# A change to a kernel

A Trainium2 kernel in raw Bass. Each change is traced through the code before it is run; then its result is given, and at the end why.

## The inputs

The reference program's inputs, by name, type and shape:

~~~text
x: float32 [4, 256, 128]
itok_B_0_15: int32 [4]
itok_B_6_14: int32 [4]
L0_cond_down_W: float32 [32, 128]
L0_cond_down_b: float32 [32]
L0_cond_up_W: float32 [128, 32]
L0_cond_up_b: float32 [128]
L0_cond_expert_W: float32 [16, 32, 32]
L0_cond_expert_b: float32 [16, 32]
L0_cond_domain_emb: float32 [16, 32]
L0_cond_ln_gamma: float32 [128]
L0_cond_ln_beta: float32 [128]
L1_cond_ln_g: float32 [128]
L1_cond_ln_b: float32 [128]
L1_cond_subj_emb: float32 [32, 64]
L1_cond_hyp_w1: float32 [64, 128]
L1_cond_hyp_b1: float32 [128]
L1_cond_hyp_w2: float32 [128, 128]
L1_cond_hyp_b2: float32 [128]
L1_cond_sty_w1: float32 [128, 64]
L1_cond_sty_b1: float32 [64]
L1_cond_sty_w2: float32 [64, 256]
L1_cond_sty_b2: float32 [256]
L1_cond_router_w: float32 [128, 8]
L1_cond_exp_w1: float32 [8, 128, 512]
L1_cond_exp_b1: float32 [8, 512]
L1_cond_exp_w2: float32 [8, 512, 128]
L1_cond_exp_b2: float32 [8, 128]
~~~

## The kernel

This version passes the check below. Parts that the changes do not touch are left out, as marked.

~~~python
from contextlib import ExitStack
import numpy as np
import concourse.bass as bass
from concourse import mybir
F32 = mybir.dt.float32
F32R = mybir.dt.float32r
I32 = mybir.dt.int32
ALU = mybir.AluOpType
ACT = mybir.ActivationFunctionType
AX = mybir.AxisListType.X
P = 128
B, S, D = 4, 256, 128
N = B * S
T = S // P
J = B * T
HALVES = 2
HN = N // HALVES
HB = B // HALVES
HJ = J // HALVES
A, DOMAINS = 32, 16
E, FF = 8, 512
FC = FF // P
SUBJ, SE, SH, SC = 32, 64, 128, 64
UNITS = HALVES * FC
RING = 4
LEAD = 3
PRE_ORDER = [(0, 0), (1, 0), (0, 1), (1, 1), (2, 0), (2, 1)]
POOL_SPLITS = (2, 4, 6, 8, 10, 12, 14, 16, 18, 20, 22)
WARM_LOAD, WARM_NORM = 9, (5, 15)
PRE_BLOCKS, PRE_UNITS = len(PRE_ORDER), len(PRE_ORDER) * FC
FIRST_UNITS = 2 * UNITS
LN_EPS, IN_EPS = 1e-5, 1e-8
C_B1, C_B2 = 0, E * UNITS
C_LNG, C_LNB, C_HB1, C_HB2, C_SB1, C_SBG, C_SBB, C_DB = range(C_B2 + E, C_B2 + E + 8)
COLS = C_DB + 1
AUG = A + 1
GROUPS = A + 2
SLOT = 64
class Packed:
    def __init__(self, **widths):
        self.at, self.width = {}, 0
        for name, width in widths.items():
            self.at[name] = (self.width, self.width + width)
            self.width += width
    def of(self, tile, name, rows=P):
        a, b = self.at[name]
        return tile[0:rows, a:b]
EARLY = Packed(down=A, cols=COLS, up=D, up_b=D)
STYLE = Packed(subj=SE, hyp1=SH, hyp2=SH, sty1=SC, sty2=2 * D, router=E)
class Count:
    def __init__(self):
        self.n = 0
    def add(self, k=1):
        self.n += k
        return k
def adapter_moe(nc, xT, ids, tables, early, style, ln_row, w_all, out):
    ctx = ExitStack()
    with ctx:
        def sb(name, shape, dt=F32):
            return ctx.enter_context(nc.sbuf_tensor(name, shape, dt))
        def sem(name):
            return ctx.enter_context(nc.semaphore(name))
# ... lines 63 to 66 left out
        ln0_sb = sb("ln0_sb", [P, 2, D])
# ... lines 68 to 89 left out
        gamma_raw = sb("gamma_raw", [P, B])
        beta_T = sb("beta_T", [P, B])
        soft = sb("soft", [P, 3, B])
        gamma_T = sb("gamma_T", [P, B])
        gamma_g = sb("gamma_g", [P, B])
        g2 = sb("g2", [P, 1])
        centred = sb("centred", [P, J, D])
        x1 = sb("x1", [P, J, D])
        stats = sb("stats", [P, 2, J, 6])
        mv = sb("mv", [P, 2, J, 2])
        std = sb("std", [P, 2, J])
        eps = sb("eps", [P, 2])
        rstd = sb("rstd", [P, 2, J])
# ... lines 103 to 105 left out
        t_mv = sb("t_mv", [P, B, 2])
# ... lines 107 to 131 left out
        scratch = nc.dram_tensor("gate_scratch", [E, N], F32, kind="Internal").ap()
        bank = [ctx.enter_context(nc.psum_tensor(f"bank{i}", [P, 512], F32)) for i in range(8)]
# ... lines 134 to 142 left out
            bank[5][0:r, c:c + B] for r, c in ((SE, 0), (SH, 8), (SH, 16), (SC, 24), (P, 32), (P, 40)))
        logit_ps = misc[0][:, S:S + J * E].rearrange("p (j e) -> p j e", e=E)
        cols = EARLY.of(early_sb, "cols")
        def col(c, rows=P):
            return cols[0:rows, c:c + 1]
        x_loaded = [sem(f"x_loaded{h}") for h in range(HALVES)]
        ids_loaded, tables_loaded, early_loaded = sem("ids_loaded"), sem("tables_loaded"), sem("early_loaded")
        style_loaded, ln0_loaded = sem("style_loaded"), sem("ln0_loaded")
        w_loaded = [sem("w0_loaded"), sem("w1_loaded"), sem("w_loaded")]
        pool_steps = sem("pool_steps")
        ident_ready, masks_ready, ones_ready = sem("ident_ready"), sem("masks_ready"), sem("ones_ready")
        vec_steps = sem("vec_steps")
        onehots_ready = sem("onehots_ready")
        w_diag_ready, up_eff_in_psum, up_eff_ready = sem("w_diag_ready"), sem("up_eff_in_psum"), sem("up_eff_ready")
        down_in_psum, gelu_ready, sum_in_psum = sem("down_in_psum"), sem("gelu_ready"), sem("sum_in_psum")
        style_in_psum, style_ready = sem("style_in_psum"), sem("style_ready")
        gamma_beta_ready = sem("gamma_beta_ready")
        soft_in, soft_exp, soft_ln = sem("soft_in"), sem("soft_exp"), sem("soft_ln")
        sum_taken = sem("sum_taken")
        var_ready, std_ready = sem("var_ready"), sem("std_ready")
        z_affine, z_ready, zT_in_psum = sem("z_affine"), sem("z_ready"), sem("zT_in_psum")
        z1_ready = sem("z1_ready")
        h3_low_ready = sem("h3_low_ready")
        affine_ready, h_rounded, h_ready = sem("affine_ready"), sem("h_rounded"), sem("h_ready")
        h_full_ready = sem("h_full_ready")
        logits_in_psum, logits_shifted, exps_ready = sem("logits_in_psum"), sem("logits_shifted"), sem("exps_ready")
        gates_ready, gates_T_in_psum, gates_T_ready = sem("gates_ready"), sem("gates_T_in_psum"), sem("gates_T_ready")
        gates_stored = sem("gates_stored")
        gate_loaded = [sem(f"gate{e}_loaded") for e in range(5)]
        w_high_ready, w_low_ready = sem("w_high_ready"), sem("w_low_ready")
        hid_in_psum = sem("hid_in_psum")
        hid_relu = sem("hid_relu")
        hid_round = sem("hid_round")
        hid_split = sem("hid_split")
        hid_split_pool = sem("hid_split_pool")
        down_done = sem("down_done")
        y_taken, y_added = sem("y_taken"), sem("y_added")
        y_gated_ready, first_added = sem("y_gated_ready"), sem("first_added")
        eps_ready = sem("eps_ready")
        yT_in_psum, out_ready, out_stored = sem("yT_in_psum"), sem("out_ready"), sem("out_stored")
        out_dram = out.rearrange("b (t p) d -> p (b t) d", p=P)
        block = ctx.enter_context(nc.Block())
        def quarter(q):
            return slice(q * 256, (q + 1) * 256)
        def w_set(e):
            return 1 if isinstance(e, int) and e == 1 else 0
        def relus_of(q):
            return q // 2 * 3 + 2 + q % 2
        def is_pool(q):
            return q in POOL_SPLITS
        @block.sync
        def _(sp):
            sp.dma_start(ids_i[:, :], ids).then_inc(ids_loaded, 16)
            sp.dma_start(xT_sb[:, 0:HN], xT[:, 0:HN]).then_inc(x_loaded[0], 16)
            sp.dma_start(style_sb[:, :], style).then_inc(style_loaded, 16)
            sp.dma_start(ln0_sb[:, :, :], ln_row.rearrange("a b d -> a (b d)")[0, :].partition_broadcast(P)
                         ).then_inc(ln0_loaded, 16)
            for e in range(2):
# ... lines 201 to 209 left out
            for k, h in enumerate((1, 0)):
                sp.wait_ge(out_ready, HB * (k + 1))
                js = slice(h * HJ, (h + 1) * HJ)
                sp.dma_start(out_dram[:, js, :], out_sb[:, js, :]).then_inc(out_stored, 16)
            sp.wait_ge(out_stored, 16 * HALVES)
        @block.gpsimd
        def _(pool):
            steps = Count()
            def split_low(e, q):
                pool.wait_ge(w_high_ready, 4 * e + q + 1)
                nc.gpsimd.tensor_tensor(w_low[w_set(e)][:, quarter(q)], w_raw[:, e, quarter(q)],
                                        w_high[w_set(e)][:, quarter(q)].bitcast(F32), ALU.subtract
                                        ).then_inc(w_low_ready, 1)
            def add_block(e, h):
                pool.wait_ge(y_taken, HALVES * e + h + 1)
                nc.gpsimd.tensor_tensor(y_sum[:, h, :], y_sum[:, h, :], y_part[:, h, :], ALU.add).then_inc(y_added, 1)
            nc.gpsimd.memset(ident[:, :], 0.0).then_inc(pool_steps, steps.add())
            nc.gpsimd.iota(domain_no[:, :], pattern=[[1, DOMAINS]], base=0, channel_multiplier=0,
                           allow_small_or_imprecise_dtypes=True).then_inc(masks_ready, 1)
            pool.wait_ge(pool_steps, steps.n)
            nc.gpsimd.affine_select(out=ident[:, :], in_=ident[:, :], compare_op=ALU.not_equal, fill=1.0,
                                    base=0, pattern=[[-1, P]], channel_multiplier=1).then_inc(ident_ready, 1)
            nc.gpsimd.iota(lane[:, :], pattern=[[0, 1]], base=0, channel_multiplier=1,
                           allow_small_or_imprecise_dtypes=True).then_inc(masks_ready, 1)
            nc.gpsimd.memset(in_sample[:, :], 1.0).then_inc(pool_steps, steps.add())
            nc.gpsimd.memset(w_diag[:, :, :], 0.0).then_inc(masks_ready, 1)
            pool.wait_ge(pool_steps, steps.n)
            nc.gpsimd.affine_select(out=in_sample[:, :], in_=in_sample[:, :], compare_op=ALU.is_ge, fill=0.0,
                                    base=0, pattern=[[-A, B]], channel_multiplier=1).then_inc(pool_steps, steps.add())
            pool.wait_ge(pool_steps, steps.n)
            nc.gpsimd.affine_select(out=in_sample[:, :], in_=in_sample[:, :], compare_op=ALU.is_ge, fill=0.0,
                                    base=A - 1, pattern=[[A, B]], channel_multiplier=-1).then_inc(masks_ready, 1)
            nc.gpsimd.iota(rank[:, :], pattern=[[-1, E]], base=E, channel_multiplier=0,
                           allow_small_or_imprecise_dtypes=True).then_inc(masks_ready, 1)
            def split_hidden(q):
                slot = q % RING
                pool.wait_ge(hid_relu, relus_of(q))
                if q % 2 == 1:
                    pool.wait_ge(hid_round, q // 2 + 1)
                nc.gpsimd.tensor_tensor(hid_low[:, slot, :], hid_full[:, slot, :], hid_high[:, slot, :].bitcast(F32),
                                        ALU.subtract).then_inc(hid_split_pool, 1)
            def gate_block(k):
                e, h = PRE_ORDER[k]
                pool.wait_ge(gate_loaded[e], 16)
                pool.wait_ge(y_taken, k + 1)
                gate = gate_all[:, e, h * HN:(h + 1) * HN]
                if e == 0:
                    nc.gpsimd.tensor_tensor(y_sum[:, h, :], y_raw[:, k, :], gate, ALU.mult).then_inc(first_added, 1)
                else:
                    pool.wait_ge(first_added, k)
                    nc.gpsimd.tensor_tensor(y_gated[:, :], y_raw[:, k, :], gate, ALU.mult).then_inc(y_gated_ready, 1)
            def add_gated(k):
                e, h = PRE_ORDER[k]
                pool.wait_ge(first_added, k)
                pool.wait_ge(y_gated_ready, sum(i > 0 for i, _ in PRE_ORDER[:k + 1]))
                nc.gpsimd.tensor_tensor(y_sum[:, h, :], y_sum[:, h, :], y_gated[:, :], ALU.add).then_inc(first_added, 1)
            def normalise(b):
                pool.wait_ge(z_affine, b + 1)
                for j in range(b * T, (b + 1) * T):
                    nc.gpsimd.tensor_scalar(z[:, j, :], x1[:, j, :], rstd[:, 1, j:j + 1], z_shift[:, j:j + 1],
                                            ALU.mult, ALU.add).then_inc(z_ready, 1)
            for q in range(4):
                split_low(0, q)
            normalise(0)
            for q in range(4):
                split_low(1, q)
            normalise(2)
            normalise(3)
            for q in POOL_SPLITS:
                if q == 6:
                    pool.wait_ge(h_full_ready, B - 1)
                    pool.wait_ge(h_rounded, B)
                    nc.gpsimd.tensor_tensor(h_low[:, 3, :], h_full[:, 3, :], h_high[:, 3, :].bitcast(F32), ALU.subtract
                                            ).then_inc(h3_low_ready, 1)
                if q == 22:
                    split_low(3, 0)
                split_hidden(q)
                if q == 12:
                    split_low(2, 0)
                if q == 14:
                    split_low(2, 1)
                    split_low(2, 2)
                if q == 16:
                    split_low(2, 3)
            split_low(3, 1)
            split_low(3, 2)
            gate_block(0)
            split_low(3, 3)
# ... lines 298 to 306 left out
            split_low(4, 3)
            pool.wait_ge(first_added, 4)
            add_block(3, 1)
            split_low(5, 0)
            split_low(5, 1)
            add_block(4, 0)
            for e in (5, 6):
# ... lines 314 to 317 left out
                split_low(e + 1, 0)
                pool.wait_ge(y_added, HALVES * e - PRE_BLOCKS)
                add_gated(e - 1)
                split_low(e + 1, 1)
                pool.wait_ge(first_added, e)
                add_block(e, 0)
            split_low(E - 1, 2)
# ... lines 325 to 328 left out
        def _(act):
# ... lines 330 to 342 left out
            def root(dst, src, scale, bias):
                roots.add()
                act.wait_ge(var_ready, roots.n)
                ac(dst, src, ACT.Sqrt, scale=scale, bias=bias).then_inc(std_ready, 1)
            def token_root(k, js):
                root(std[:, k, js], mv[:, k, js, 1], 1.0, eps[:, 0:1])
            def feature_root(h):
                bs = slice(h * HB, (h + 1) * HB)
                root(t_std[:, bs], t_mv[:, bs, 1], g2[:, 0:1], eps[:, 1:2])
            def tiles(b, n=1):
                return slice(b * T, (b + n) * T)
            def softplus():
                nc.scalar.preload_act_table_set("natural_log_exp_and_others")
                act.wait_ge(soft_in, 1)
                ac(soft[:, 1, :], soft[:, 0, :], ACT.Exp).then_inc(soft_exp, 1)
                act.wait_ge(soft_exp, 1)
                ac(soft[:, 2, :], soft[:, 1, :], ACT.Ln, bias=1.0).then_inc(soft_ln, 1)
                nc.scalar.preload_act_table(ACT.Sqrt)
            def round_h(b):
                act.wait_ge(affine_ready, b // HB + 1)
                if b % HB == HB - 1:
                    act.wait_ge(h_full_ready, b)
                ac(h_high[:, b, :], zT_ps[b], ACT.Identity, bias=shift_T[:, b:b + 1],
                   scale=scale_T[:, b:b + 1]).then_inc(h_rounded, 1)
            def round_first_weights(e):
                act.wait_ge(w_loaded[e], 16)
                for q in range(4):
                    ac(w_high[e][:, quarter(q)], w_raw[:, e, quarter(q)], ACT.Copy).then_inc(w_high_ready, 1)
            def relu_unit(e, u, q=None, between=None):
                q = UNITS * e + u if q is None else q
                slot = u % RING
                act.wait_ge(hid_in_psum, q + 1)
                bias = cols[:, bass.ds(C_B1 + e * UNITS + u, 1)]
                ac(hid_full[:, slot, :], hid_ps[slot][:, :], ACT.Relu, bias=bias).then_inc(hid_relu, 1)
                if between is not None:
                    between()
                if u % 2 == 0:
                    ac(hid_high[:, slot, :], hid_ps[slot][:, :], ACT.Relu, bias=bias).then_inc(hid_relu, 1)
            def relu_pre(q, between=None):
                e, h = PRE_ORDER[q // FC]
                relu_unit(e, h * FC + q % FC, q, between)
            act.wait_ge(eps_ready, 1)
            token_root(0, tiles(0, 2))
            round_first_weights(0)
            act.wait_ge(style_in_psum, 4)
            ac(sty1_T[:, :], sty1_ps, ACT.Relu, bias=col(C_SB1, SC)).then_inc(style_ready, 1)
            round_first_weights(1)
            act.wait_ge(style_in_psum, 6)
            ac(gamma_raw[:, :], gam_ps, ACT.Identity, bias=col(C_SBG)).then_inc(gamma_beta_ready, 1)
            ac(beta_T[:, :], bet_ps, ACT.Identity, bias=col(C_SBB)).then_inc(gamma_beta_ready, 1)
            token_root(1, tiles(0))
            token_root(1, tiles(1))
            softplus()
            token_root(0, tiles(2, 2))
            feature_root(0)
            round_h(0)
            round_h(1)
            relu_pre(0, between=lambda: token_root(1, tiles(2)))
            relu_pre(1)
            token_root(1, tiles(3))
            relu_pre(2)
            relu_pre(3)
            relu_pre(4)
            feature_root(1)
            round_h(2)
            round_h(3)
            relu_pre(5)
            for q in range(6, 11):
                relu_pre(q)
                if q == 8:
                    nc.scalar.preload_act_table(ACT.Exp)
            act.wait_ge(logits_shifted, 1)
            ac(gt[:, 1, :, :], gt[:, 0, :, :], ACT.Exp).then_inc(exps_ready, 1)
            for q in range(11, 22):
                relu_pre(q)
            for h in range(HALVES):
# ... lines 419 to 426 left out
        def _(pe):
            mm = nc.tensor.matmul
            def down(b):
                if b % HB == 0:
                    pe.wait_ge(x_loaded[b // HB], 16)
                row = (b % HB) * SLOT
                mm(down_ps[b // HB][row:row + A, 0:S], EARLY.of(early_sb, "down"), xT_sb[:, b * S:(b + 1) * S],
                   start=True, stop=True, tile_position=(0, row)).then_inc(down_in_psum, 1)
            def residual(b):
                for t in range(T):
                    mm(sum_ps[b][:, t, :], xT_sb[:, (b * T + t) * P:(b * T + t + 1) * P], ident[:, :],
                       start=(t == 0), stop=False, skip_group_check=True)
            def up(b):
                pe.wait_ge(gelu_ready, b + 1)
                row = (b % HB) * SLOT
                for t in range(T):
                    last = mm(sum_ps[b][:, t, :], hidden[row:row + AUG, b // HB, t * P:(t + 1) * P],
                              up_eff[row:row + AUG, b // HB, :], start=False, stop=True, skip_group_check=True)
                last.then_inc(sum_in_psum, 1)
            def transpose_z(b):
                if b == 1:
                    pe.wait_ge(z1_ready, 1)
                else:
                    pe.wait_ge(z_ready, T * max(b, 1))
                for t in range(T):
                    last = nc.tensor.transpose(zT_ps[b][:, t * P:(t + 1) * P], z[:, b * T + t, :], ident[:, :])
                last.then_inc(zT_in_psum, 1)
            def router(h):
                for j in range(h * HJ, (h + 1) * HJ):
                    last = mm(logit_ps[:, j, :], h_full[:, j // T, (j % T) * P:(j % T + 1) * P],
                              STYLE.of(style_sb, "router"), start=True, stop=True, skip_group_check=True)
                last.then_inc(logits_in_psum, 1)
            def three(ps, k, w, moving_low, moving_high, first, last_, first_low=None):
                mm(ps, w_low[k][:, w], moving_high, start=first, stop=False)
                mm(ps, w_high[k][:, w], moving_high, start=False, stop=False)
                if first_low is not None:
                    pe.wait_ge(h_ready, first_low)
                    if first_low == HALVES:
                        pe.wait_ge(h3_low_ready, 1)
                return mm(ps, w_high[k][:, w], moving_low, start=False, stop=last_)
            def first_product(e, u, first_low=None):
                half, c = u // FC, u % FC
                if u in (0, 2):
                    pe.wait_ge(w_low_ready, 4 * e + u // 2 + 1)
                moving = [t[:, half * HB:(half + 1) * HB, :].rearrange("p b s -> p (b s)") for t in (h_low, h_high)]
                three(hid_ps[u % RING][:, :], w_set(e), slice(c * P, (c + 1) * P), *moving, True, True,
                      first_low).then_inc(hid_in_psum, 1)
            def second_product(e, u, q, blk):
# ... lines 475 to 477 left out
                if isinstance(q, int) and q < PRE_UNITS:
                    in_order = sum(is_pool(i) == is_pool(q) for i in range(q + 1))
                    pe.wait_ge(hid_split_pool if is_pool(q) else hid_split, in_order)
                else:
                    pe.wait_ge(hid_split, q + 1 - len(POOL_SPLITS))
# ... lines 483 to 486 left out
            def blk_parity(blk, u):
                return blk % 2 if isinstance(blk, int) else u // FC
            def pre_first(q, first_low=None):
                e, h = PRE_ORDER[q // FC]
                first_product(e, h * FC + q % FC, first_low)
            def warm(n):
                for _ in range(n):
                    mm(bank[3][:, 0:P], ident[:, :], ident[:, :], start=True, stop=True)
            def pre_second(q):
                e, h = PRE_ORDER[q // FC]
                second_product(e, h * FC + q % FC, q, q // FC)
# ... lines 498 to 504 left out
            for b in range(B):
                row = (b % HB) * SLOT
                last = mm(up_eff_ps[row:row + SLOT, (b // HB) * D:(b // HB + 1) * D], w_diag[:, b, :],
                          EARLY.of(early_sb, "up"), start=True, stop=True, tile_position=(0, row),
                          skip_group_check=True)
            last.then_inc(up_eff_in_psum, 1)
            pe.wait_ge(style_loaded, 16)
            pe.wait_ge(onehots_ready, 1)
# ... lines 513 to 523 left out
            mm(hyp2_ps, STYLE.of(style_sb, "hyp2"), hyp1_T[:, :], start=True, stop=True).then_inc(style_in_psum, 1)
            residual(2)
            pe.wait_ge(style_ready, 3)
            mm(sty1_ps, STYLE.of(style_sb, "sty1"), hyp2_T[:, :], start=True, stop=True).then_inc(style_in_psum, 1)
            residual(3)
            pe.wait_ge(style_ready, 4)
            sty2 = STYLE.of(style_sb, "sty2", SC)
            mm(gam_ps, sty2[:, 0:D], sty1_T[:, :], start=True, stop=True).then_inc(style_in_psum, 1)
            mm(bet_ps, sty2[:, D:2 * D], sty1_T[:, :], start=True, stop=True).then_inc(style_in_psum, 1)
            up(2)
            up(3)
            warm(WARM_NORM[0])
            transpose_z(0)
            pe.wait_ge(soft_in, 1)
            transpose_z(1)
            warm(WARM_NORM[1])
            pe.wait_ge(h_rounded, HB)
            pre_first(0, first_low=1)
            for q in range(1, 8):
                pre_first(q)
                if q == 3:
                    router(0)
                if q in (3, 4):
                    transpose_z(q - 1)
                if q >= LEAD:
                    pre_second(q - LEAD)
            pe.wait_ge(h_rounded, B)
            for q in range(8, 21):
                pre_first(q, first_low=2 if q == 8 else None)
                pre_second(q - LEAD)
                if q == 8:
                    router(1)
            pre_first(21)
            pe.wait_ge(gates_ready, 1)
            for h in range(HALVES):
                for j in range(HJ):
                    last = nc.tensor.transpose(misc[1 - h][0:E, j * P:(j + 1) * P], gates[:, h * HJ + j, :], ident[:, :])
                last.then_inc(gates_T_in_psum, 1)
            pre_second(21 - LEAD)
            for q in range(22, PRE_UNITS):
                pre_first(q)
                pre_second(q - LEAD)
            def expert(e):
                for u in range(UNITS):
                    first_product(e, u)
                    back = u < LEAD
                    second_product(e - back, (u - LEAD) % UNITS, UNITS * e + u - LEAD,
                                   HALVES * e - 1 if back else HALVES * e + (u - LEAD) // FC)
            for u in range(UNITS):
                first_product(3, u)
                if u < LEAD:
                    pre_second(PRE_UNITS - LEAD + u)
                else:
                    second_product(3, u - LEAD, PRE_UNITS + u - LEAD, PRE_BLOCKS + (u - LEAD) // FC)
            with pe.Fori(4, E) as e:
# ... lines 579 to 589 left out
            for b in range(HB, B):
                pe.wait_ge(y_taken, HALVES * E - 1 + b - HB + 1)
                for t in range(T):
                    j = (b - HB) * T + t
                    last = mm(sum_last[b - HB][:, t * P:(t + 1) * P], y_part[:, 1, j * P:(j + 1) * P], ident[:, :],
                              start=False, stop=True, skip_group_check=True)
                last.then_inc(yT_in_psum, 1)
            pe.wait_ge(y_added, HALVES * (E - 1) + 1 - PRE_BLOCKS)
            for j in range(HJ):
                last = nc.tensor.transpose(misc[0][:, j * P:(j + 1) * P], y_sum[:, 0, j * P:(j + 1) * P], ident[:, :])
            last.then_inc(yT_in_psum, 1)
        @block.vector
        def _(ve):
            v = nc.vector
            steps = Count()
            def own():
                ve.wait_ge(vec_steps, steps.n)
            v.memset(eps[:, 0:1], LN_EPS)
# ... lines 608 to 615 left out
            own()
            v.tensor_scalar(dom[:, 0:1], ids_f[:, 0:1], 0.0, None, ALU.is_ge).then_inc(vec_steps, steps.add())
            v.tensor_scalar(dom[:, 1:2], ids_f[:, 0:1], 0.0, float(DOMAINS - 1), ALU.max, ALU.min
                            ).then_inc(vec_steps, steps.add())
# ... lines 620 to 628 left out
            own()
            v.tensor_scalar(pick[:, 1, :], pick[:, 0, :], dom[:, 2:3], None, ALU.mult).then_inc(vec_steps, steps.add())
            v.tensor_scalar(dom[:, 3:4], dom[:, 2:3], -1.0, 1.0, ALU.mult, ALU.add).then_inc(vec_steps, steps.add())
            v.tensor_scalar(subj[:, 2, :], subj[:, 1, :], 0.0, float(SUBJ - 1), ALU.max, ALU.min
# ... lines 633 to 635 left out
            v.tensor_tensor(picked[:, 0:AUG, :], tables_sb[:, 0:AUG, :],
                            pick[:, 1, :].unsqueeze(1).broadcast_to([P, AUG, DOMAINS]), ALU.mult
                            ).then_inc(vec_steps, steps.add())
            v.tensor_tensor(picked[:, AUG, :], tables_sb[:, AUG, :], pick[:, 0, :], ALU.mult
                            ).then_inc(vec_steps, steps.add())
            v.tensor_scalar(onehot_s[:, :], subj[:, 2, :], lane[0:SUBJ, :], None, ALU.is_equal).then_inc(onehots_ready, 1)
            own()
            v.tensor_reduce(w_sel[:, :], picked[:, :, :], AX, ALU.add).then_inc(vec_steps, steps.add())
            own()
            v.scalar_tensor_tensor(w_eff[:, 0:A], eye_a[:, :], dom[:, 3:4], w_sel[:, 0:A], ALU.mult, ALU.add
                                   ).then_inc(vec_steps, steps.add())
            v.tensor_tensor(w_eff[:, A:AUG], w_sel[:, A:AUG], w_sel[:, AUG:GROUPS], ALU.add
                            ).then_inc(vec_steps, steps.add())
            ve.wait_ge(masks_ready, 4)
            own()
            v.tensor_tensor(w_diag[:, :, 0:AUG], w_eff[:, :].unsqueeze(1).broadcast_to([P, B, AUG]),
                            in_sample[:, :].unsqueeze(2).broadcast_to([P, B, AUG]), ALU.mult).then_inc(w_diag_ready, 1)
            ve.wait_ge(early_loaded, 16)
            v.tensor_scalar(g2[:, :], col(C_LNG), col(C_LNG), None, ALU.mult).then_inc(vec_steps, steps.add())
            ve.wait_ge(up_eff_in_psum, 1)
            v.tensor_tensor(up_eff[:, :, :], up_eff_ps.rearrange("p (h d) -> p h d", d=D),
                            EARLY.of(early_sb, "up_b").unsqueeze(1).broadcast_to([P, HALVES, D]), ALU.add
                            ).then_inc(up_eff_ready, 1)
            def style_step(k):
                ve.wait_ge(style_in_psum, k + 1)
                if k == 0:
                    v.tensor_copy(se_T[:, :], se_ps).then_inc(style_ready, 1)
                elif k == 1:
                    v.tensor_scalar(hyp1_T[:, :], hyp1_ps, col(C_HB1), 0.0, ALU.add, ALU.max).then_inc(style_ready, 1)
                else:
                    v.tensor_scalar(hyp2_T[:, :], hyp2_ps, col(C_HB2), None, ALU.add).then_inc(style_ready, 1)
            def minus_abs():
                ve.wait_ge(gamma_beta_ready, 2)
                v.scalar_tensor_tensor(soft[:, 0, :], gamma_raw[:, :], -1.0, gamma_raw[:, :], ALU.mult, ALU.min
                                       ).then_inc(soft_in, 1)
            def softplus():
                ve.wait_ge(soft_ln, 1)
                v.scalar_tensor_tensor(gamma_T[:, :], gamma_raw[:, :], 0.0, soft[:, 2, :], ALU.max, ALU.add
                                       ).then_inc(vec_steps, steps.add())
                own()
                v.tensor_scalar(gamma_T[:, :], gamma_T[:, :], 1e-8, None, ALU.add).then_inc(vec_steps, steps.add())
                own()
                v.tensor_scalar(gamma_g[:, :], gamma_T[:, :], col(C_LNG), None, ALU.mult).then_inc(vec_steps, steps.add())
            mark = {}
            asked = Count()
            root_of = {}
            def after(stage):
                ve.wait_ge(vec_steps, mark[stage])
            def ask(key):
                asked.add()
                root_of[key] = asked.n
            def tiles(b, n=1):
                return range(b * T, (b + n) * T)
            def token_stats(k, b, src):
                for j in tiles(b):
                    v.bn_stats(stats[:, k, j, :], src(j)).then_inc(vec_steps, steps.add())
                mark["stats", k, b] = steps.n
            def token_mv(k, b, n=1):
                after(("stats", k, b + n - 1))
                for j in tiles(b, n):
                    last = v.bn_aggr(mv[:, k, j, :], stats[:, k, j, :])
                    if j < (b + n) * T - 1:
                        last.then_inc(vec_steps, steps.add())
                ask(("token", k, b))
                last.then_inc(var_ready, 1)
            def sum_stats(b):
                ve.wait_ge(sum_in_psum, b + 1)
                token_stats(0, b, lambda j: sum_ps[b][:, j % T, :])
            def sum_rstd(h):
                js = slice(h * HJ, (h + 1) * HJ)
                ve.wait_ge(std_ready, root_of["token", 0, h * HB])
                v.reciprocal(rstd[:, 0, js], std[:, 0, js]).then_inc(vec_steps, steps.add())
                mark["sum_rstd", h] = steps.n
            def centre(b):
                ve.wait_ge(var_ready, root_of["token", 0, b // HB * HB])
                for j in tiles(b):
                    v.scalar_tensor_tensor(centred[:, j, :], sum_ps[b][:, j % T, :], mv[:, 0, j, 0:1],
                                           ln0_sb[:, 0, :], ALU.subtract, ALU.mult).then_inc(sum_taken, 1)
            def adapter_out(b):
                after(("sum_rstd", b // HB))
                for j in tiles(b):
                    ve.wait_ge(sum_taken, j + 1)
                    v.scalar_tensor_tensor(x1[:, j, :], centred[:, j, :], rstd[:, 0, j:j + 1], ln0_sb[:, 1, :],
                                           ALU.mult, ALU.add).then_inc(vec_steps, steps.add())
                mark["x1", b] = steps.n
            def x1_stats(b):
                after(("x1", b))
                token_stats(1, b, lambda j: x1[:, j, :])
            def x1_rstd(b):
                js = slice(b * T, (b + 1) * T)
                ve.wait_ge(std_ready, root_of["token", 1, b])
                v.reciprocal(rstd[:, 1, js], std[:, 1, js]).then_inc(vec_steps, steps.add())
                mark["x1_rstd", b] = steps.n
            def x1_shift(b):
                js = slice(b * T, (b + 1) * T)
                after(("x1_rstd", b))
                v.scalar_tensor_tensor(z_shift[:, js], mv[:, 1, js, 0], -1.0, rstd[:, 1, js], ALU.mult, ALU.mult
                                       ).then_inc(z_affine, 1)
            def feature_stats(b):
                ve.wait_ge(zT_in_psum, b + 1)
                v.bn_stats(t_stats[:, b, :], zT_ps[b]).then_inc(vec_steps, steps.add())
                mark["f_stats", b] = steps.n
            def feature_mv(h):
                for b in range(h * HB, (h + 1) * HB):
                    after(("f_stats", b))
                    last = v.bn_aggr(t_mv[:, b, :], t_stats[:, b, :])
                    if b % HB < HB - 1:
                        last.then_inc(vec_steps, steps.add())
                last.then_inc(var_ready, 1)
                ask(("feature", h))
            def normalise(b):
                ve.wait_ge(z_affine, b + 1)
                for j in tiles(b):
                    last = v.tensor_scalar(z[:, j, :], x1[:, j, :], rstd[:, 1, j:j + 1], z_shift[:, j:j + 1],
                                           ALU.mult, ALU.add)
                    if j % T < T - 1:
                        last.then_inc(vec_steps, steps.add())
                last.then_inc(z1_ready, 1)
            def feature_offset(h):
                bs = slice(h * HB, (h + 1) * HB)
                ve.wait_ge(var_ready, root_of["feature", h])
                v.tensor_scalar(t_mean[:, bs], t_mv[:, bs, 0], col(C_LNG), col(C_LNB), ALU.mult, ALU.add
                                ).then_inc(vec_steps, steps.add())
                own()
                v.tensor_scalar(t_off[:, bs], t_mean[:, bs], -1.0, col(C_LNB), ALU.mult, ALU.add
                                ).then_inc(vec_steps, steps.add())
                own()
                v.tensor_tensor(t_off[:, bs], t_off[:, bs], gamma_T[:, bs], ALU.mult).then_inc(vec_steps, steps.add())
            def feature_affine(h):
                bs = slice(h * HB, (h + 1) * HB)
                ve.wait_ge(std_ready, root_of["feature", h])
                v.reciprocal(t_rstd[:, bs], t_std[:, bs]).then_inc(vec_steps, steps.add())
                own()
                v.tensor_tensor(t_off[:, bs], t_off[:, bs], t_rstd[:, bs], ALU.mult).then_inc(vec_steps, steps.add())
                v.tensor_tensor(scale_T[:, bs], gamma_g[:, bs], t_rstd[:, bs], ALU.mult).then_inc(vec_steps, steps.add())
                own()
                v.tensor_tensor(shift_T[:, bs], t_off[:, bs], beta_T[:, bs], ALU.add).then_inc(affine_ready, 1)
            def full_h(b):
                if b % HB == HB - 1:
                    ve.wait_ge(affine_ready, b // HB + 1)
                else:
                    ve.wait_ge(h_rounded, b + 1)
                v.tensor_scalar(h_full[:, b, :], zT_ps[b], scale_T[:, b:b + 1], shift_T[:, b:b + 1], ALU.mult, ALU.add
                                ).then_inc(h_full_ready, 1)
            def low_h(b):
                ve.wait_ge(h_full_ready, (b // HB + 1) * HB)
                ve.wait_ge(h_rounded, b + 1)
                last = v.tensor_tensor(h_low[:, b, :], h_full[:, b, :], h_high[:, b, :].bitcast(F32), ALU.subtract)
                if b > 0:
                    last.then_inc(h_ready, 1)
                else:
                    last.then_inc(vec_steps, steps.add())
            def round_weights(e, q, products, value):
                ve.wait_ge(w_loaded[2], 16)
                ve.wait_ge(products, value)
                v.tensor_copy(w_high[0][:, quarter(q)],
                              w_raw[:, bass.ds(e, 1), quarter(q)].rearrange("p a n -> p (a n)")).then_inc(w_high_ready, 1)
            def split_hidden(u, q, relus, rounds):
                slot = u % RING
                ve.wait_ge(hid_relu, relus)
                if u % 2 == 1:
                    v.tensor_copy(hid_high[:, slot, :], hid_full[:, slot, :]).then_inc(hid_round, 1)
                    ve.wait_ge(hid_round, rounds)
                v.tensor_tensor(hid_low[:, slot, :], hid_full[:, slot, :], hid_high[:, slot, :].bitcast(F32),
                                ALU.subtract).then_inc(hid_split, 1)
            def split_pre(q):
                if is_pool(q):
                    if q % 2 == 1:
                        ve.wait_ge(hid_relu, relus_of(q))
                        v.tensor_copy(hid_high[:, q % RING, :], hid_full[:, q % RING, :]).then_inc(hid_round, 1)
                else:
                    split_hidden(q, q, relus_of(q), q // 2 + 1)
            def split_loop(e, u):
                split_hidden(u, UNITS * e + u, UNITS // 2 * 3 * e + u // 2 * 3 + 2 + u % 2,
                             UNITS // 2 * e + u // 2 + 1)
            def take_pre(k):
                ve.wait_ge(down_done, FC * (k + 1))
                v.tensor_scalar(y_raw[:, k, :], y_ps[k % 2][:, :], col(C_B2 + PRE_ORDER[k][0]), None, ALU.add
                                ).then_inc(y_taken, 1)
            def take_block(e, h):
                ve.wait_ge(down_done, UNITS * e + FC * (h + 1))
                if not (isinstance(e, int) and e == 3):
                    ve.wait_ge(y_added, HALVES * e + h - 1 - PRE_BLOCKS)
                v.scalar_tensor_tensor(y_part[:, h, :], y_ps[h][:, :], cols[:, bass.ds(C_B2 + e, 1)],
                                       gate_all[:, bass.ds(e, 1), h * HN:(h + 1) * HN].rearrange("p a n -> p (a n)"),
                                       ALU.add, ALU.mult).then_inc(y_taken, 1)
# ... lines 822 to 824 left out
            sum_stats(1)
            token_mv(0, 0, HB)
            style_step(2)
            ve.wait_ge(ln0_loaded, 16)
            centre(0)
            sum_rstd(0)
            adapter_out(0)
            centre(1)
            x1_stats(0)
            adapter_out(1)
            token_mv(1, 0)
            x1_stats(1)
            minus_abs()
            token_mv(1, 1)
            x1_rstd(0)
            x1_shift(0)
            x1_rstd(1)
            sum_stats(2)
            x1_shift(1)
            normalise(1)
            sum_stats(3)
            token_mv(0, HB, HB)
            feature_stats(0)
            softplus()
            centre(2)
            feature_stats(1)
            feature_mv(0)
            feature_offset(0)
            sum_rstd(1)
            feature_affine(0)
            full_h(1)
            full_h(0)
            low_h(0)
            low_h(1)
            adapter_out(2)
            x1_stats(2)
            centre(3)
            token_mv(1, 2)
            adapter_out(3)
            x1_rstd(2)
            x1_stats(3)
            x1_shift(2)
            token_mv(1, 3)
            split_pre(0)
            x1_rstd(3)
            x1_shift(3)
            split_pre(1)
            feature_stats(2)
            split_pre(2)
            feature_stats(3)
            feature_mv(1)
            split_pre(3)
            feature_offset(1)
            feature_affine(1)
            full_h(3)
            full_h(2)
            low_h(2)
            split_pre(5)
            split_pre(6)
            split_pre(7)
            take_pre(0)
            split_pre(8)
            def bc(a):
                return a.unsqueeze(2).broadcast_to([P, J, E])
            rank_b = rank[:, :].unsqueeze(1).broadcast_to([P, J, E])
            def g_shift():
                ve.wait_ge(logits_in_psum, HALVES)
                v.tensor_reduce(gs[:, 0, :], logit_ps, AX, ALU.max).then_inc(vec_steps, steps.add())
                own()
                v.tensor_tensor(gt[:, 0, :, :], logit_ps, bc(gs[:, 0, :]), ALU.subtract).then_inc(logits_shifted, 1)
            def g_probs():
                ve.wait_ge(exps_ready, 1)
                v.tensor_reduce(gs[:, 1, :], gt[:, 1, :, :], AX, ALU.add).then_inc(vec_steps, steps.add())
                own()
                v.reciprocal(gs[:, 2, :], gs[:, 1, :]).then_inc(vec_steps, steps.add())
                own()
                v.tensor_tensor(gt[:, 2, :, :], gt[:, 1, :, :], bc(gs[:, 2, :]), ALU.mult).then_inc(vec_steps, steps.add())
                own()
            def g_top(src, best, hit, at, onehot):
                v.tensor_reduce(best, src, AX, ALU.max).then_inc(vec_steps, steps.add())
                own()
                v.tensor_tensor(hit, src, bc(best), ALU.is_equal).then_inc(vec_steps, steps.add())
                own()
                v.tensor_tensor(hit, hit, rank_b, ALU.mult).then_inc(vec_steps, steps.add())
                own()
                v.tensor_reduce(at, hit, AX, ALU.max).then_inc(vec_steps, steps.add())
                own()
                v.tensor_tensor(onehot, rank_b, bc(at), ALU.is_equal).then_inc(vec_steps, steps.add())
                own()
            def g_first():
                g_top(gt[:, 2, :, :], gs[:, 3, :], gt[:, 3, :, :], gs[:, 4, :], gt[:, 4, :, :])
                v.scalar_tensor_tensor(gt[:, 5, :, :], gt[:, 4, :, :], -2.0, gt[:, 2, :, :], ALU.mult, ALU.add
                                       ).then_inc(vec_steps, steps.add())
                own()
            def g_second():
                g_top(gt[:, 5, :, :], gs[:, 5, :], gt[:, 6, :, :], gs[:, 6, :], gt[:, 7, :, :])
            def g_renorm():
                v.tensor_tensor(gs[:, 7, :], gs[:, 3, :], gs[:, 5, :], ALU.add).then_inc(vec_steps, steps.add())
                own()
                v.reciprocal(gs[:, 7, :], gs[:, 7, :]).then_inc(vec_steps, steps.add())
                own()
                v.tensor_tensor(gs[:, 8, :], gs[:, 3, :], gs[:, 7, :], ALU.mult).then_inc(vec_steps, steps.add())
                v.tensor_tensor(gs[:, 9, :], gs[:, 5, :], gs[:, 7, :], ALU.mult).then_inc(vec_steps, steps.add())
                own()
                v.tensor_tensor(gt[:, 4, :, :], gt[:, 4, :, :], bc(gs[:, 8, :]), ALU.mult).then_inc(vec_steps, steps.add())
                v.tensor_tensor(gt[:, 7, :, :], gt[:, 7, :, :], bc(gs[:, 9, :]), ALU.mult).then_inc(vec_steps, steps.add())
                own()
                v.tensor_tensor(gates[:, :, :], gt[:, 4, :, :], gt[:, 7, :, :], ALU.add).then_inc(gates_ready, 1)
# ... lines 933 to 961 left out
            split_pre(23)
            def expert(e, last=False):
                round_weights(e, 2, down_done, UNITS * e - 2)
                split_loop(e, 0)
# ... lines 966 to 997 left out
            for k, (b, ps) in enumerate(((2, sum_last[0][:, 0:S]), (3, sum_last[1][:, 0:S]),
                                         (0, misc[0][:, 0:S]), (1, misc[0][:, S:2 * S]))):
                ve.wait_ge(yT_in_psum, min(k, HB) + 1)
                v.tensor_tensor(out_sb[:, b * T:(b + 1) * T, :], ps.rearrange("p (t d) -> p t d", d=D),
                                x1[:, b * T:(b + 1) * T, :], ALU.add).then_inc(out_ready, 1)
def _padded(a):
    a = np.asarray(a)
    full = np.zeros((P,) + a.shape[1:], a.dtype)
    full[:a.shape[0]] = a
    return full
def _column(a):
    return _padded(np.reshape(a, (-1, 1)))
def _slots(a):
    full = np.zeros((HB, SLOT), np.asarray(a).dtype)
    full[:, :A] = np.asarray(a)
    return full.reshape(P, 1)
def kernel(x, itok_B_0_15, itok_B_6_14, L0_cond_down_W, L0_cond_down_b, L0_cond_up_W, L0_cond_up_b,
# ... lines 1015 to 1030 left out
    early = np.concatenate([f["down"].T, cols, np.tile(f["up"].T, (B, 1)), up_b], axis=1)
    tables = np.concatenate([f["expert"].transpose(1, 2, 0), np.asarray(L0_cond_expert_b).T[:, None, :],
                             np.asarray(L0_cond_domain_emb).T[:, None, :]], axis=1)
    tables = np.tile(tables, (B, 1, 1))
    ids = np.concatenate([np.repeat(np.asarray(itok_B_0_15), A).reshape(P, 1),
                          np.tile(np.asarray(itok_B_6_14), (P, 1))], axis=1)
# ... lines 1037 to 1048 left out
    args = [nc.dram_tensor(k, v.shape, mybir.dt.from_np(v.dtype), kind="ExternalInput").ap()
            for k, v in arrays.items()]
    args.append(nc.dram_tensor("out_dram", (B, S, D), F32, kind="ExternalOutput").ap())
# ... lines 1052 to 1055 left out
~~~

## The check

Each version is built for the chip and then run in the instruction-level simulator with its race detector on. The run must end, and the outputs must be finite and agree with the reference within bounds. A version can fail by a data race, a semaphore race, a deadlock, NaN or inf, wrong values, a read of memory that it has not written, or a refusal by the build. The simulator fills memory that was never written with NaN and refuses most reads of bytes that still belong to an earlier tile.

## Change 1, to the kernel above

~~~diff
--- before.py
+++ after.py
@@ -26,7 +26,7 @@
 LEAD = 3
 PRE_ORDER = [(0, 0), (1, 0), (0, 1), (1, 1), (2, 0), (2, 1)]
 POOL_SPLITS = (2, 4, 6, 8, 10, 12, 14, 16, 18, 20, 22)
-WARM_LOAD, WARM_NORM = 9, (5, 15)
+WARM_LOAD, WARM_NORM = 9, (3, 13)
 PRE_BLOCKS, PRE_UNITS = len(PRE_ORDER), len(PRE_ORDER) * FC
 FIRST_UNITS = 2 * UNITS
 LN_EPS, IN_EPS = 1e-5, 1e-8
@@ -161,6 +161,7 @@
         sum_taken = sem("sum_taken")
         var_ready, std_ready = sem("var_ready"), sem("std_ready")
         z_affine, z_ready, zT_in_psum = sem("z_affine"), sem("z_ready"), sem("zT_in_psum")
+        sum_rstd_ready, x1_ready = sem("sum_rstd_ready"), sem("x1_ready")
         z1_ready = sem("z1_ready")
         h3_low_ready = sem("h3_low_ready")
         affine_ready, h_rounded, h_ready = sem("affine_ready"), sem("h_rounded"), sem("h_ready")
@@ -263,6 +264,16 @@
                 pool.wait_ge(first_added, k)
                 pool.wait_ge(y_gated_ready, sum(i > 0 for i, _ in PRE_ORDER[:k + 1]))
                 nc.gpsimd.tensor_tensor(y_sum[:, h, :], y_sum[:, h, :], y_gated[:, :], ALU.add).then_inc(first_added, 1)
+            def adapter_out(b):
+                pool.wait_ge(sum_rstd_ready, 1)
+                for j in range(b * T, (b + 1) * T):
+                    pool.wait_ge(sum_taken, j + 1)
+                    nc.gpsimd.tensor_scalar(centred[:, j, :], centred[:, j, :], rstd[:, 0, j:j + 1], None, ALU.mult
+                                            ).then_inc(pool_steps, steps.add())
+                pool.wait_ge(pool_steps, steps.n)
+                nc.gpsimd.tensor_tensor(x1[:, b * T:(b + 1) * T, :], centred[:, b * T:(b + 1) * T, :],
+                                        ln0_sb[:, 1, :].unsqueeze(1).broadcast_to([P, T, D]), ALU.add
+                                        ).then_inc(x1_ready, 1)
             def normalise(b):
                 pool.wait_ge(z_affine, b + 1)
                 for j in range(b * T, (b + 1) * T):
@@ -273,6 +284,7 @@
             normalise(0)
             for q in range(4):
                 split_low(1, q)
+            adapter_out(3)
             normalise(2)
             normalise(3)
             for q in POOL_SPLITS:
@@ -393,8 +405,8 @@
             token_root(1, tiles(0))
             token_root(1, tiles(1))
             softplus()
+            feature_root(0)
             token_root(0, tiles(2, 2))
-            feature_root(0)
             round_h(0)
             round_h(1)
             relu_pre(0, between=lambda: token_root(1, tiles(2)))
@@ -668,14 +680,19 @@
                 ve.wait_ge(gamma_beta_ready, 2)
                 v.scalar_tensor_tensor(soft[:, 0, :], gamma_raw[:, :], -1.0, gamma_raw[:, :], ALU.mult, ALU.min
                                        ).then_inc(soft_in, 1)
-            def softplus():
-                ve.wait_ge(soft_ln, 1)
-                v.scalar_tensor_tensor(gamma_T[:, :], gamma_raw[:, :], 0.0, soft[:, 2, :], ALU.max, ALU.add
-                                       ).then_inc(vec_steps, steps.add())
-                own()
-                v.tensor_scalar(gamma_T[:, :], gamma_T[:, :], 1e-8, None, ALU.add).then_inc(vec_steps, steps.add())
-                own()
-                v.tensor_scalar(gamma_g[:, :], gamma_T[:, :], col(C_LNG), None, ALU.mult).then_inc(vec_steps, steps.add())
+            def softplus(k):
+                if k == 0:
+                    ve.wait_ge(soft_ln, 1)
+                    v.scalar_tensor_tensor(gamma_T[:, :], gamma_raw[:, :], 0.0, soft[:, 2, :], ALU.max, ALU.add
+                                           ).then_inc(vec_steps, steps.add())
+                elif k == 1:
+                    after("softplus")
+                    v.tensor_scalar(gamma_T[:, :], gamma_T[:, :], 1e-8, None, ALU.add).then_inc(vec_steps, steps.add())
+                else:
+                    after("softplus")
+                    v.tensor_scalar(gamma_g[:, :], gamma_T[:, :], col(C_LNG), None, ALU.mult
+                                    ).then_inc(vec_steps, steps.add())
+                mark["softplus"] = steps.n
             mark = {}
             asked = Count()
             root_of = {}
@@ -704,22 +721,32 @@
             def sum_rstd(h):
                 js = slice(h * HJ, (h + 1) * HJ)
                 ve.wait_ge(std_ready, root_of["token", 0, h * HB])
-                v.reciprocal(rstd[:, 0, js], std[:, 0, js]).then_inc(vec_steps, steps.add())
-                mark["sum_rstd", h] = steps.n
+                last = v.reciprocal(rstd[:, 0, js], std[:, 0, js])
+                if h == 0:
+                    last.then_inc(vec_steps, steps.add())
+                    mark["sum_rstd", h] = steps.n
+                else:
+                    last.then_inc(sum_rstd_ready, 1)
             def centre(b):
                 ve.wait_ge(var_ready, root_of["token", 0, b // HB * HB])
                 for j in tiles(b):
                     v.scalar_tensor_tensor(centred[:, j, :], sum_ps[b][:, j % T, :], mv[:, 0, j, 0:1],
                                            ln0_sb[:, 0, :], ALU.subtract, ALU.mult).then_inc(sum_taken, 1)
             def adapter_out(b):
-                after(("sum_rstd", b // HB))
+                if b < HB:
+                    after(("sum_rstd", 0))
+                else:
+                    ve.wait_ge(sum_rstd_ready, 1)
                 for j in tiles(b):
                     ve.wait_ge(sum_taken, j + 1)
                     v.scalar_tensor_tensor(x1[:, j, :], centred[:, j, :], rstd[:, 0, j:j + 1], ln0_sb[:, 1, :],
                                            ALU.mult, ALU.add).then_inc(vec_steps, steps.add())
                 mark["x1", b] = steps.n
             def x1_stats(b):
-                after(("x1", b))
+                if b < B - 1:
+                    after(("x1", b))
+                else:
+                    ve.wait_ge(x1_ready, 1)
                 token_stats(1, b, lambda j: x1[:, j, :])
             def x1_rstd(b):
                 js = slice(b * T, (b + 1) * T)
@@ -843,24 +870,25 @@
             x1_shift(1)
             normalise(1)
             sum_stats(3)
+            softplus(0)
             token_mv(0, HB, HB)
             feature_stats(0)
-            softplus()
-            centre(2)
+            softplus(1)
             feature_stats(1)
+            softplus(2)
             feature_mv(0)
             feature_offset(0)
-            sum_rstd(1)
             feature_affine(0)
             full_h(1)
             full_h(0)
             low_h(0)
+            sum_rstd(1)
             low_h(1)
+            centre(2)
+            centre(3)
             adapter_out(2)
             x1_stats(2)
-            centre(3)
             token_mv(1, 2)
-            adapter_out(3)
             x1_rstd(2)
             x1_stats(3)
             x1_shift(2)
~~~

### Trace

1. The diff, in order.
   - `WARM_NORM` goes from (5, 15) to (3, 13): fewer `ident` matmuls into `bank[3]`.
   - Semaphores `sum_rstd_ready` and `x1_ready` are added.
   - Pool gains `adapter_out(b)`, on `centred`, `rstd[:, 0]`, `ln0_sb` and `x1`, called for b = 3 before `normalise(2)`.
   - ACT: `feature_root(0)` moves ahead of `token_root(0, tiles(2, 2))`; this touches `t_mv`, `t_std`, `mv`, `std`, `var_ready` and `std_ready`.
   - Vector: `softplus` becomes three parts, on `gamma_T` and `gamma_g`.
   - Vector: `sum_rstd(1)` increments `sum_rstd_ready`, `adapter_out` for b ≥ 2 waits on it, and `x1_stats(3)` waits on `x1_ready`.
   - Vector call order: `sum_rstd(1)`, `centre(2)` and `centre(3)` come later, and `adapter_out(3)` is gone.

2. Warm matmuls. `warm(n)` has no increments, so no count depends on n. The first `WARM_NORM` call is `warm(3)` and the second `warm(13)`; neither carried a wait. Order on PE between its neighbours is unchanged.

3. Pool `adapter_out(3)`: are its sources ready? `T = 256 // 128 = 2`, so j is 6, then 7. The waits are `sum_rstd_ready >= 1` and `sum_taken >= 7`, then 8. Vector's `centre` calls run 0, 1, 2, 3 with two increments each, so 7 and 8 belong to tiles 6 and 7. `rstd[:, 0, 4:8]` comes from the reciprocal that carries `sum_rstd_ready`. `ln0_sb` was awaited by Vector through `ln0_loaded` before `centre(0)`, ahead of every `sum_taken`, so Pool inherits it.

4. Pool's own steps. Earlier `steps.add()` calls are the ident memset, the in_sample memset and one affine_select: n = 3. The two multiplies make 4 and 5, and `pool.wait_ge(pool_steps, steps.n)` waits for 5. The Trainium skill's GPSIMD reference says consecutive Pool instructions are no barrier between cores; this wait separates the multiplies from the add. All operands are SBUF. `x1[:, 6:8, :]` and the broadcast are both [128, 2, 128], so shapes agree.

5. Readers of the new `x1` tiles. Vector's `x1_stats(3)` waits `x1_ready >= 1`. Pool's `normalise(3)` waits `z_affine >= 4`, where `x1_shift(3)` follows those stats on Vector. The final Vector add also follows that wait. Could this be a cycle? Pool needs `sum_taken` 8 and `sum_rstd_ready` 1, both issued by Vector before `x1_stats(3)`; Pool's preceding `split_low(1, q)` needs only `w_high_ready` up to 8, from ACT's early `round_first_weights`. No cycle.

6. `softplus` parts. Part 0 waits `soft_ln` and records `mark["softplus"]`; parts 1 and 2 wait on the preceding part's mark. `feature_offset(0)` calls `own()` twice before reading `gamma_T`, covering the 1e-8 add. `feature_affine(0)` reads `gamma_g` after an `own()`, covering part 2. Closed.

7. The root order. `root` on ACT does `roots.add()` and `act.wait_ge(var_ready, roots.n)`, so the nth root waits merely for the nth increment, whatever that increment stands for.
   - ACT now: root 1 is token (0, 0), root 2 token (1, 0), root 3 token (1, 1), root 4 `feature_root(0)`, root 5 `token_root(0, tiles(2, 2))`.
   - Vector increments: 1 `token_mv(0, 0, HB)`, 2 `token_mv(1, 0)`, 3 `token_mv(1, 1)`, 4 `token_mv(0, HB, HB)`, 5 `feature_mv(0)`.
   - Was the Vector order swapped to match? In the new list `token_mv(0, HB, HB)` still stands after `softplus(0)`, before `feature_stats(0)`, and `feature_mv(0)` stands after `softplus(2)`. It was not.

8. What does root 4 read? `feature_root(0)` reads `t_mv[:, 0:2, 1]` after `var_ready >= 4`. That value is reached when `mv[:, 0, 4:8, :]` is complete. The writers of `t_mv[:, 0, :]` and `t_mv[:, 1, :]` are the two `bn_aggr` in `feature_mv(0)`, whose last increment makes `var_ready` 5. Does another ACT wait cover them? ACT's earlier waits are `soft_in`, `soft_exp` and lower counts, all met before Vector gets past `softplus(0)`. None follows `feature_mv(0)`. `preload_act_table(ACT.Sqrt)` is no synchronisation. So the ACT read and the Vector writes of `t_mv` are unordered.

9. Likely timing. At `var_ready` 4, Vector still has `feature_stats(0)`, `softplus(1)`, `feature_stats(1)`, `softplus(2)` and two aggregates to issue, the stats also waiting on `zT_in_psum`. ACT has only its table load in the way, so it probably reads `t_mv` before its first write. The simulated bytes would then be NaN. The unordered pair exists whether or not the read is early.

10. Consumers of the swapped roots. `ask` gives token (0, 2) number 4 and feature 0 number 5. `feature_affine(0)` waits `std_ready >= 5`, so both roots have finished. `sum_rstd(1)` waits only for 4, which is now the feature root, but it follows `feature_affine(0)` on Vector, so 5 has been observed. That mismatch closes; the `t_mv` read in step 8 does not. Root 6, `token_root(1, tiles(2))`, again matches `token_mv(1, 2)`.

11. Later `centre(2)`. It reads `sum_ps[2]` after `affine_ready` 1 has been given, whereas before it preceded it. PE's `pre_first(0)` follows `h_rounded >= 2`. Whether `hid_ps` shares a bank with `sum_ps[2]` is in left-out lines 134 to 142, so nothing is concluded.

12. Weighing. The Pool block, split softplus and new semaphores are ordered. The certain fault is `feature_root(0)` taking the `var_ready` increment of `token_mv(0, HB, HB)` as its own, leaving its read of `t_mv` unordered with both `bn_aggr` writes. The missing order holds on every schedule. The forecast is that the race detector reports a data race on `t_mv` between ACT and Vector.

Verdict before the run: it fails with a data race (chance of passing: 3 in 100).

### Result

The version failed with a data race.

~~~text
RaceCondition: Single-core race (core 0)
WRITE(t_mv) without proper synchronization with prior op READ(t_mv) which is Activation instruction #24, but this WRITE is only synchronized with Activation instructions through #23.
Prior Instruction I-295 : ACT Activation wait:S[var_ready]>=4 out=[dt.float32@t_std_set:[[4, 128], [1, 2]]] in=[dt.float32@t_mv_set+1:[[8, 128], [2, 2]], dt.float32@eps_set+1:[[2, 128], [1, 1]], dt.float32@g2_set:[[1, 128], [1, 1]], 0] func=ActivationFunctionType.Sqrt  update:S[std_ready]++1
Current Instruction I-1071 : DVE BNStatsAggregate wait:S[vec_steps]>=47 out=[dt.float32@t_mv_set:[[8, 128], [1, 2]]] in=[dt.float32@t_stats_set:[[24, 128], [1, 6]]]  update:S[vec_steps]++1
~~~

## Trying a fix

Steps 7 and 8 found it: Activation I-295 reads `t_mv` after `var_ready` 4, and DVE I-1071, the `bn_aggr` under `vec_steps` 47, is the unordered write. Moving `token_mv(0, HB, HB)` behind `feature_mv(0)` gives each root its own count and keeps the earlier `feature_root(0)`.

~~~diff
--- before.py
+++ after.py
@@ -872,5 +872,4 @@
             sum_stats(3)
             softplus(0)
-            token_mv(0, HB, HB)
             feature_stats(0)
             softplus(1)
@@ -878,4 +877,5 @@
             softplus(2)
             feature_mv(0)
+            token_mv(0, HB, HB)
             feature_offset(0)
             feature_affine(0)
~~~

`feature_mv(0)` now gives `var_ready` 4 and `token_mv(0, HB, HB)` gives 5, matching the ACT roots; `ask` renumbers the waits of `feature_offset(0)`, `feature_affine(0)`, `sum_rstd(1)` and `centre`. The moved call needs only older sum statistics, so no cycle appears. The main risk is step 11: the later `centre(2)` may share a bank with `hid_ps` in left-out lines, a fault the first race could have hidden. Chance of passing: 85 in 100.

The patched version failed with a data race.

~~~text
PsumBankConflict: PSUM bank conflict (core 0): PE WRITE(bank6) and the earlier DVE READ(bank6) both use PSUM bank 6, partitions 0-31, and nothing orders them: the earlier instruction is DVE instruction #88 and engine PE is only synchronized with DVE instructions through #86. Two engines may not access one 2048-byte PSUM bank within the same 32-partition quadrant at the same time, reads included and whether or not their bytes overlap (here partitions 0-127 on DVE and 0-127 on PE): the bank is one single-ported RAM per partition and the hardware does not arbitrate. On trn2 the NEFF runs to completion and NRT reports TRAINIUM_NC_ERROR_TYPE_PSUM_COLLISION (NRT_EXEC_COMPLETED_WITH_ERR, code 1004), a colliding read can return corrupted data and a colliding Activation or DVE write is mostly dropped; measured for every pairing of a PE write, an Activation read or write and a DVE read or write in one block, clean across quadrants and across banks. Order the two with a semaphore wait, or put them on different banks. (neuron-cc's scheduler fences such pairs, in a pass concourse does not run; Ti
~~~

### A second try, on top of the first

The first fault is gone; another that it hid now shows. DVE #88 reads `bank6` while a PE write knows DVE only through #86. Likely #86 is `low_h(1)`, which gives `h_ready`, and #88 the second read of `sum_ps[2]` in `centre(2)`; the PE write is then a product of `pre_first` into a `hid_ps` slot on that bank. The bank map is left out and the message's tail is cut. The change moved `centre(2)` from before `feature_affine(0)` to after `low_h(1)`, so neither `h_rounded` nor `h_ready` covers it. Both reads must precede `affine_ready`, because `pre_first(0)` writes after `h_rounded` 2, before its `h_ready` wait. Placing `centre(2)` before `feature_affine(0)` covers every slot. `centre(3)` already followed `low_h(1)` in the passing kernel.

~~~diff
--- before.py
+++ after.py
@@ -879,4 +879,5 @@
             token_mv(0, HB, HB)
             feature_offset(0)
+            centre(2)
             feature_affine(0)
             full_h(1)
@@ -885,5 +886,4 @@
             sum_rstd(1)
             low_h(1)
-            centre(2)
             centre(3)
             adapter_out(2)
~~~

Both reads of `centre(2)` now precede `affine_ready`, which `round_h` awaits before giving `h_rounded`, so PE's products follow them. `centre(2)` waits for `var_ready` 5, already issued by `token_mv(0, HB, HB)`, and `sum_taken` keeps its order, so no count or cycle changes. A further conflict through the left-out bank map or `centre(3)` remains possible but unlikely, as `centre(3)` stays earlier than in the passing kernel's call list. Chance of passing: 88 in 100.

The patched version passed the check.

The run confirms both orders together; the patched version was not run on a chip. Naming `pre_first` and `hid_ps` was a guess at left-out lines: `router(0)`, writing `logit_ps`, fits the message too. "Both reads must precede `affine_ready`" is too strong: a PE wait for `sum_taken` 6 before the conflicting write would also order it. The patch cures both faults and gives up the late place of `centre(2)`.

## Why change 1 failed

The rule comes from `root` itself: the nth root gets the nth increment of `var_ready`, so ACT's roots and Vector's increments must stand in one order. Before the change they did.

The second fault has its own rule: two engines may not use one PSUM bank in the same quadrant unordered, whichever bytes they touch. Before the change `centre(2)` stood ahead of `feature_affine(0)`, and `affine_ready`, then `h_rounded`, carried that order to PE. No wait on `sum_taken` is printed on PE. That `sum_ps[2]` lies in `bank6` is inferred from the count: the two reads of `centre(2)` directly follow `low_h(1)`, which gives `h_ready`. The bank lines are left out, so the printed code does not settle whether the PE write is a product of `pre_first` or `router(0)` into `logit_ps`.

A chip could be harmed by the first fault: the Trainium skill's architecture overview says engines run in parallel and unsynchronised access to the same memory is a real hazard. An early root takes old bytes into `t_std`, then `scale_T`. Not run. By the skill's PSUM page, a bank collision raises an error, and colliding reads can return wrong data.

The trace in hindsight. Step 7 decided the first fault by setting ACT's root order beside Vector's increments, and step 8 named the `t_mv` pair. The first message settles step 9's timing in the simulator: the read came before the first aggregate.

Step 11 saw the lost order of `centre(2)` but looked only at `pre_first(0)` and `hid_ps`, and concluded nothing. The second run shows that a fault was there. The later PE writes that had been ordered by the same chain, `router(0)` among them, needed the same question. Step 1 is wrong about `centre(3)`: the diff moves it ahead of `adapter_out(2)` and `x1_stats(2)`, so it comes earlier, not later. In the patched version `centre(2)` again precedes `affine_ready`, so the choice between the two does not matter.

To carry over. When a call is moved whose wait value is a running count, write the waiting order beside the order in which the other engine increments that semaphore, and check that each count still stands for the data read. When a PSUM access is moved later, check which accesses of other engines to the same bank and quadrant were ordered behind it only by its old place.
